# A change to a kernel

A Trainium2 kernel in raw Bass. Each change is traced through the code before it is run; then its result is given, and at the end why.

## The inputs

From the reference program:

~~~python
kernel_name = 'mk_macaron_d1_jaxref_r4_77af8a'
~~~

The reference program's inputs, by name, type and shape:

~~~text
L0_attn_hidden_states: float32 [8, 512, 256]
L0_attn_Wq: float32 [256, 256]
L0_attn_bq: float32 [256]
L0_attn_Wk: float32 [256, 256]
L0_attn_bk: float32 [256]
L0_attn_Wv: float32 [256, 256]
L0_attn_bv: float32 [256]
L0_attn_Wo: float32 [256, 256]
L0_attn_bo: float32 [256]
L0_attn_pos_bias: float32 [16, 128, 128]
L0_ffn_macro_w: float32 [256, 4]
L0_ffn_micro_w: float32 [4, 256, 2]
L0_ffn_gate_w: float32 [8, 256, 512]
L0_ffn_up_w: float32 [8, 256, 512]
L0_ffn_down_w: float32 [8, 512, 256]
~~~

## The kernel

This version passes the check below. Parts that the changes do not touch are left out, as marked.

~~~python
import concourse.bass as bass
from concourse import mybir
from contextlib import ExitStack
F32 = mybir.dt.float32
I32 = mybir.dt.int32
F16 = mybir.dt.float16
ALU = mybir.AluOpType
ACT = mybir.ActivationFunctionType
AX = mybir.AxisListType
P = 128
B, S, D = 8, 512, 256
T = B * S
NT = T // P
TB = S // P
DC = D // P
F = 512
FC = F // P
G, E = 4, 2
NEXP = G * E
NS = NT + G - 1
NR = G + NEXP
C_W, C_MEAN, C_RSTD, C_TOK, RW = D, D + 2, D + 3, D + 4, D + 5
CAP = T + P
SPARE = G * CAP
H, HD = 16, 16
W, STRIDE = 128, 64
NWIN = (S - W) // STRIDE + 1
HQ = 4
NQ = H // HQ
UNITS = NWIN * NQ
HS = 2 * HD
NB = 4
HC = P // HD
# ... lines 34 to 42 left out
H_SCALE = 2.0 ** 15 / (X_SCALE * W_SCALE * (2 * D) ** 2)
# ... lines 44 to 47 left out
SPLIT = (5, 6, 7)
OPEN = 1
NORM_STEPS, ROUTE_STEPS, TABLE_STEPS = 3, 21, 18
# ... lines 51 to 57 stand in the diff
        def sb(name, shape, dt=F32):
            return ctx.enter_context(nc.sbuf_tensor(name, shape, dt))
        def sem(name):
# ... lines 61 to 63 left out
        mid = nc.dram_tensor("mid", [T + (G + 1) * P, D], F32, kind="Internal").ap()
# ... lines 65 to 75 left out
        km = big[:, 0:H * S].rearrange("p (h s) -> p h s", h=H)
# ... lines 77 to 85 left out
        pads = sb("pads", [P, G + 1, RW])
        pads_i = pads[:].bitcast(I32)
        wr = sb("wr", [P, DC, NR])
# ... lines 89 to 108 left out
        place = sb("place", [P, TB, G])
# ... lines 110 to 133 left out
        yt = sb("yt", [P, D])
# ... lines 135 to 147 left out
        nbias = part(H, W)
        wq_s, wk_s, wv_s = part(DC, D), part(DC, D), part(DC, D)
        wo_s = part(DC, D)
        bv_s = part(D)
        bo_s = part(D)
        xb = part(TB, D)
        kt = part(DC, S)
        sbias = part(NB, HQ, W)
        prob = w_all[:, NMAT * CH:(NMAT + AHEAD) * CH].rearrange("p (u h k) -> p u h k", u=NB, h=HQ)
        qt = (part(DC, S), sb("qt1", [P, DC, S])[:])
        va = (part(NWIN, H, HS), sb("va1", [P, NWIN, H, HS])[:])
        pt_s = part(2, HQ * W)
        nmax = part(NB, HQ)
        rsum = part(2, H)
        rinv = part(H)
        rexp = part(H, HD)
        vsum = part(DC * W)
        qkb = part(3, DC)
        inv_count = part(NWIN)
# ... lines 167 to 174 stand in the diff
        wr_loaded, w_loaded, w_reloaded = sem("wr_loaded"), sem("w_loaded"), sem("w_reloaded")
        norm_step, var_ready, rstd_ready = sem("norm_step"), sem("var_ready"), sem("rstd_ready")
        xa_ready, xnt_psum, xnt_ready = sem("xa_ready"), sem("xnt_psum"), sem("xnt_ready")
        logits_done, ex_ready, route_step = sem("logits_done"), sem("ex_ready"), sem("route_step")
        oh_ready, rank_done, pos_ready = sem("oh_ready"), sem("rank_done"), sem("pos_ready")
# ... lines 180 to 194 left out
        proj_done, k_ready, q_ready, v_ready = sem("proj_done"), sem("k_ready"), sem("q_ready"), sem("v_ready")
        km_loaded = [sem("km_loaded0"), sem("km_loaded1")]
        s_done, sb_ready, p_ready = sem("s_done"), sem("sb_ready"), sem("p_ready")
        pt_psum, pt_ready, pv_done = sem("pt_psum"), sem("pt_ready"), sem("pv_done")
        rinv_ready, rexp_ready, rb_done, vsum_ready, ct_ready = (
            sem("rinv_ready"), sem("rexp_ready"), sem("rb_done"), sem("vsum_ready"), sem("ct_ready"))
        va_shifted, res_biased = sem("va_shifted"), sem("res_biased")
# ... lines 202 to 204 left out
        def prep_use(b):
            return b * 2 + (B - 2) if type(b) is not int or b > 1 else B + b
        def route_use(b):
            return b * 2 + (B + 3) if type(b) is not int or b < B - 2 else 2 * B + b
        def flat(v):
            return v.rearrange("p a d -> p (a d)")
        SIDE = {0: ("stats0",), 1: ("stats1",), 3: ("norm0",), 4: ("norm1",), 5: ("o0",), 6: ("o1", "add0"),
# ... lines 212 to 219 stand in the diff
        def steps(u, first_, last):
            return [s for s in SIDE.get(u, ()) if not (last if s in PREP else first_)]
        def ahead(b, u, last):
            if u + 2 < UNITS:
                return b, u + 2
            return None if last else (b + 1, u + 2 - UNITS)
# ... lines 226 to 240 left out
        def _(sp):
            for s in km_loaded:
                sp.sem_inc(s, OPEN)
            def load_x(r, par):
                sp.dma_start(rows_in(r, tiles)[:, :, 0:D], x_in[bass.ds(r, 1)].rearrange("a (t p) d -> p (a t) d", p=P)
# ... lines 246 to 256 left out
            for e in range(NEXP):
                for k, w, chunks in ((2 * e, gate_w, DC), (2 * e + 1, up_w, DC), (NGU + e, down_w, FC)):
                    sp.dma_start(w32(k).rearrange("p (c n) -> p c n", c=chunks),
# ... lines 260 to 269 stand in the diff
                    at_ = tile_start[0:1, bass.ds(j, 1)] if type(j) is not int else tile_start[0:1, j:j + 1]
                    row = sp.value_load(at_, min_val=0, max_val=SPARE)
                    dst = tiles[:, j, :] if type(j) is int else flat(tiles[:, bass.ds(j, 1), :])
                    sp.dma_start(dst, sorted_rows[bass.ds(row, P), :]).then_inc(xs_loaded, 16)
                def load_after(j):
                    sp.wait_ge(xs_loaded, (j + t0) * 16)
                    load(j)
                load(0)
                if n == 0:
                    sp.wait_ge(w_low, NMAT)
                    with sp.Fori(1, NGU + 1) as j:
                        load_after(j)
                        k = j - 1
                        sp.dma_start(saved[bass.ds(k, 1)].rearrange("a p n -> p (a n)"),
                                     w16[:, bass.ds(k * (2 * CH), 2 * CH)]).then_inc(w_saved, 16)
                with sp.Fori(1 if n else NGU + 1, NS) as j:
                    load_after(j)
            ffn(0)
# ... lines 288 to 298 left out
            def rows_of(b):
                if type(b) is int:
                    return mid[b * S:(b + 1) * S, :].rearrange("(t p) d -> p t d", p=P)
                return mid[bass.ds(b * S, S), :].rearrange("(t p) d -> p t d", p=P)
            def load_batch(b):
# ... lines 304 to 322 stand in the diff
                if not last:
                    sp.wait_ge(k_ready, b * DC + 2 * DC)
# ... lines 325 to 335 stand in the diff
            two_by_two(sp, batch)
            sp.wait_ge(stage_free, B - 1 + OPEN)
            sp.dma_start(stage[:, :, 0:D], rows_of(B - 1)).then_inc(res_loaded, 16)
            sp.wait_ge(res_ready, B * TB + OPEN)
# ... lines 340 to 343 left out
            ffn(1)
            sp.wait_ge(y_scattered, 16 * NS * 2)
        @block.gpsimd
        def _(pool):
            for v, c in ((ident, 0.0), (tri, 1.0), (ones, 1.0), (mhalf, -0.5), (pads, 0.0), (seen, 0.0)):
# ... lines 349 to 362 left out
            pool.iota(pads_i[:, :, C_TOK], pattern=[[P, G + 1]], base=T, channel_multiplier=1).then_inc(const_made, 1)
# ... lines 364 to 366 left out
            def scatter(r, k, rows, place_no, counted):
                pool.wait_ge(rstd_ready, k + 1)
                pool.wait_ge(pos_ready, r + 1)
# ... lines 370 to 373 left out
            def scatter_pads(n):
                pool.wait_ge(tables_ready, n + 1)
                for g in range(G):
                    pool.indirect_dma_start(sorted_rows, bass.IndirectOffsetOnAxis(ap=pad_pos[:, g:g + 1], axis=0),
                                            pads[:, g, :], None).then_inc(pads_scattered, 16)
            def ffn(n, dst):
                def put(j):
                    pool.wait_ge(y_ready, j + (n * NS + 1) + OPEN)
                    pool.sem_inc(scatter_open, 1)
                    pool.indirect_dma_start(dst, bass.IndirectOffsetOnAxis(ap=yidx[:, 0:1], axis=0),
                                            yt[:], None).then_inc(y_scattered, 16)
                    pool.wait_ge(y_scattered, (j + (n * NS + 1)) * 16)
                    pool.sem_inc(y_free, 1)
                with pool.Fori(0, NS) as j:
                    put(j)
            pool.sem_inc(y_free, OPEN)
            pool.sem_inc(stage_free, OPEN)
            power(0, ln_t[:, 5, :], rows_in(0, tiles)[:, :, C_RSTD])
            for r in range(B):
                if r < B - 1:
# ... lines 394 to 399 stand in the diff
                pool.memset(v, 0.0).then_inc(apads_made, 1)
            pool.memset(km[:], 0.0).then_inc(apads_made, 1)
            last_block = S // STRIDE - 1
            over = [(1 if k in (0, last_block) else 2) + (1 if k >= last_block - 1 else 0) for k in range(last_block + 1)]
            for n in range(NWIN):
                for half in range(2):
                    pool.wait_ge(*((icount_made, 2 * n + half) if n or half else (apads_made, 3)))
                    pool.memset(inv_count[half * STRIDE:(half + 1) * STRIDE, n:n + 1],
                                (2.0 if n == NWIN - 1 else 1.0) / over[n + half]).then_inc(icount_made, 1)
            pool.wait_ge(icount_made, 2 * NWIN)
            power(prep_use(0), ln_t[:, 5, :], ln_t[:, 4, :])
            pool.wait_ge(aw_loaded, 16 * ATTN_LOADS)
            def accumulate(b, par, n):
                pool.wait_ge(ct_ready, b * NWIN + (n + 1))
                pool.wait_ge(acc_done if n else ctx_zero, b * NWIN + n if n else b + 1)
                win = ctxt[par][:, :, n * STRIDE:n * STRIDE + W]
                pool.tensor_tensor(win, win, ct[:, (par + n) % 2], ALU.add).then_inc(acc_done, 1)
            def bias_residual(b):
                pool.wait_ge(res_loaded, (b + 1) * 16)
                pool.tensor_tensor(stage[:, :, 0:D], stage[:, :, 0:D],
                                   bo_s.unsqueeze(1).to_broadcast([P, TB, D]), ALU.add).then_inc(res_biased, 1)
            def batch(b, par, first_, last):
                if not last:
                    power(prep_use(b + 1), ln_t[:, 5, :], ln_t[:, 4, :])
                if not first_:
                    pool.wait_ge(o_done, (b - 1) * TB + OPEN)
                    pool.sem_inc(batch_open, 1)
                pool.memset(ctxt[par][:], 0.0).then_inc(ctx_zero, 1)
                if not first_:
                    bias_residual(b - 1)
                    accumulate(b - 1, 1 - par, NWIN - 1)
                for n in range(NWIN - 1):
                    accumulate(b, par, n)
                    if n == 1 and not first_:
                        power(route_use(b - 1), ln_t[:, 5, :], stage[:, :, C_RSTD])
                    if n == 4 and not first_:
                        scatter(b + (B - 1), route_use(b - 1), stage, B, scattered[1])
# ... lines 437 to 447 left out
        def _(act):
# ... lines 449 to 453 left out
            def copy_xnt(k, dst=xnt):
                for c in range(DC):
                    act.wait_ge(xnt_psum, k * DC + (c + 1 + OPEN))
                    nc.scalar.copy(dst[:, c, :], bank[6 + c][:]).then_inc(xnt_ready, 1)
            def exp_logits(r, lg):
                act.wait_ge(logits_done, r + 1)
                nc.scalar.activation(ex[:], lg[:, 0:TB * NR].rearrange("p (t r) -> p t r", r=NR),
                                     ACT.Exp, scale=-1.0).then_inc(ex_ready, 1)
            def ffn(n):
                t0 = n * NS
                def silu(j, e, first_=False):
                    act.wait_ge(gu_done, j * E + (t0 * E + e + 1))
                    if not first_:
                        act.wait_ge(h_ready, j * E + (t0 * E + e - 1))
                    nc.scalar.activation(sl[:, e], bank[2 * e][:], ACT.Silu, scale=back[:, 0:1]).then_inc(silu_done, 1)
                def high_xt(j):
                    act.wait_ge(xt_psum, j + (t0 + 1) + OPEN)
                    nc.scalar.activation(xt[:, 0], bank[7][:, 0:D].rearrange("p (c t) -> p c t", c=DC), ACT.Copy,
                                         scale=X_SCALE).then_inc(xt_high, 1)
                def high_ht(j, e):
                    act.wait_ge(ht_psum, j * E + (t0 * E + e + 1))
                    nc.scalar.copy(ht[:, e, 0], bank[4 + e][:]).then_inc(ht_high, 1)
                nc.scalar.preload_act_table(ACT.Silu)
                high_xt(0)
                silu(0, 0, True)
                high_xt(1)
                silu(0, 1, True)
                high_ht(0, 0)
                with act.Fori(1, NS - 1) as j:
                    silu(j, 0)
                    high_ht(j - 1, 1)
                    high_xt(j + 1)
                    silu(j, 1)
                    high_ht(j, 0)
                j = NS - 1
                silu(j, 0)
                high_ht(j - 1, 1)
                silu(j, 1)
                high_ht(j, 0)
                high_ht(j, 1)
            nc.scalar.preload_act_table(ACT.Exp)
            copy_xnt(0)
            with act.Fori(0, SPLIT[0]) as r:
                exp_logits(r, bank[2])
                copy_xnt(r + 1)
            act.wait_ge(scales_ready, 1)
            for r in SPLIT:
# ... lines 501 to 503 left out
                exp_logits(r, bank[2])
# ... lines 505 to 508 left out
            ffn(0)
            nc.scalar.preload_act_table(ACT.Exp)
            act.wait_ge(aw_loaded, 16 * ATTN_LOADS)
            nc.scalar.mul(qkb[:, 2, :], qkb[:, 0, :], -1.0 / HD ** 0.5).then_inc(qb_ready, 1)
            act.wait_ge(qb_ready, 1)
# ... lines 514 to 530 stand in the diff
                    act.wait_ge(sb_ready, b * UNITS + (u + 1))
                    if u >= NB or not first_:
                        act.wait_ge(pt_psum, b * UNITS + (u - NB + 1))
                    for h in range(HQ):
                        a = nc.scalar.activation(prob[:, u % NB, h], sbias[:, u % NB, h], ACT.Exp,
# ... lines 536 to 551 stand in the diff
                            copy_k(b + 1, int(s[-1]))
                        if s in ("copy_q0", "copy_q1"):
                            copy_q(b + 1, 1 - par, int(s[-1]))
            copy_xnt(prep_use(0))
            copy_k(0, 0)
            copy_k(0, 1)
# ... lines 558 to 566 stand in the diff
            for s in (xnt_psum, xt_psum, s_done, o_done):
                pe.sem_inc(s, OPEN)
            def transpose(dst, src):
                return nc.tensor.transpose(dst, src, ident[:])
            def turn_batch(k):
                pe.wait_ge(xa_ready, k * TB + TB)
# ... lines 573 to 576 left out
            def logits(r, k, lg, src=xnt):
                pe.wait_ge(xnt_ready, k * DC + DC)
                for t in range(TB):
                    for c in range(DC):
                        mm = nc.tensor.matmul(lg[:, t * NR:(t + 1) * NR], src[:, c, t * P:(t + 1) * P], wr[:, c, :],
                                              start=(c == 0), stop=(c == DC - 1))
                mm.then_inc(logits_done, 1)
            def rank(r, rk):
                pe.wait_ge(oh_ready, r + 1)
                nc.tensor.matmul(rk[:, 0:TB * G], tri[:], oh[:].rearrange("p t g -> p (t g)"), start=True, stop=False)
                nc.tensor.matmul(rk[:, 0:TB * G], ones[:], seen[:, 0:TB].rearrange("p t g -> p (t g)"),
                                 start=False, stop=True).then_inc(rank_done, 1)
            def ffn(n, tot):
# ... lines 590 to 599 left out
                def gate_up(j, g, e, first_=False):
# ... lines 601 to 603 left out
                    for w in range(2):
                        for i, (hx, hw, c) in enumerate(parts(DC)):
                            mm = nc.tensor.matmul(bank[2 * e + w][:], xt[:, hx, c, :],
                                                  flat(gu16[:, bass.ds(g * E + e, 1), w, hw, c, :]),
                                                  start=(i == 0), stop=(i == 3 * DC - 1))
                    mm.then_inc(gu_done, 1)
                def th(j, e):
                    pe.wait_ge(h_ready, j * E + (t0 * E + e + 1))
                    pe.wait_ge(ht_ready, j * E + (t0 * E + e - 1) + OPEN)
# ... lines 613 to 615 left out
                def down(j, g, e):
                    pe.wait_ge(ht_ready, j * E + (t0 * E + e + 1) + OPEN)
                    if e == 0:
                        pe.wait_ge(y_ready, j + t0 + OPEN)
                    for i, (hh, hw, f) in enumerate(parts(FC)):
                        mm = nc.tensor.matmul(bank[6][:, 0:D], ht[:, e, hh, f * P:(f + 1) * P],
                                              flat(d16[:, bass.ds(g * E + e, 1), hw, f, :]),
                                              start=(e == 0 and i == 0), stop=(e == E - 1 and i == 3 * FC - 1))
                    if e == E - 1:
                        mm.then_inc(d_done, 1)
# ... lines 626 to 670 left out
            with pe.Fori(SPLIT[0], B - 1) as r:
                logits(r, r, bank[2])
                turn_batch(r + 1)
                rank(r, bank[3])
            logits(B - 1, B - 1, bank[2])
            rank(B - 1, bank[3])
            ffn(0, bank[2])
            pe.wait_ge(aw_loaded, 16 * ATTN_LOADS)
            pe.wait_ge(apads_made, 3)
            def project(b, m, c, w):
                mm = nc.tensor.matmul(bank[6 + m][:], w[:, c, m * P:(m + 1) * P], xnt[:, c, :],
                                      start=(c == 0), stop=(c == DC - 1))
                if c == DC - 1:
                    mm.then_inc(proj_done, 1)
            def project_v(b, t):
                if t < 2:
                    pe.wait_ge(q_ready, b * DC + (t + 1))
                else:
                    pe.wait_ge(v_ready, b * TB + (t - 1))
                for c in range(DC):
                    mm = nc.tensor.matmul(bank[6 + t % 2][:, 0:D], xnt[:, c, t * P:(t + 1) * P], wv_s[:, c, :],
                                          start=(c == 0), stop=(c == DC - 1))
                mm.then_inc(proj_done, 1)
            def project_out(b, par, t, ready=None):
                if t == 0:
                    pe.wait_ge(acc_done, (b + 1) * NWIN)
                if ready:
                    pe.wait_ge(*ready)
                if t >= 2:
                    pe.wait_ge(res_ready, b * TB + (t - 1) + OPEN)
                for c in range(DC):
                    mm = nc.tensor.matmul(bank[6 + t % 2][:, 0:D], ctxt[par][:, c, t * P:(t + 1) * P], wo_s[:, c, :],
                                          start=(c == 0), stop=(c == DC - 1))
                mm.then_inc(o_done, 1)
# ... lines 705 to 714 stand in the diff
                                 qt[par][:, q * HQ // HC, n * STRIDE:n * STRIDE + W],
                                 km[:, q * HQ:(q + 1) * HQ, n * STRIDE:n * STRIDE + W],
                                 start=True, stop=True).then_inc(s_done, 1)
            def turn(b, u, early):
# ... lines 719 to 721 left out
                for h in range(HQ):
                    tr = transpose(bank[2 + u % 2][:, h * W:(h + 1) * W], prob[:, u % NB, h])
                tr.then_inc(pt_psum, 1)
            def values(b, par, u, first_):
                n, q = divmod(u, NQ)
                if u == 0:
# ... lines 728 to 748 stand in the diff
            def batch(b, par, first_, last):
                for u in range(UNITS):
                    if ahead(b, u, last):
                        b2, u2 = ahead(b, u, last)
                        scores(b2, par if u2 > u else 1 - par, u2, False)
                    turn(b, u, first_ and u < 2)
                    if u:
# ... lines 756 to 766 stand in the diff
                                pe.wait_ge(res_ready, b * TB + OPEN)
                            turn_batch(prep_use(b + 1))
                        if s[0] == "k":
                            m, c = int(s[1]), int(s[2])
                            if m == 0 and c == 0:
                                pe.wait_ge(xnt_ready, prep_use(b + 1) * DC + DC)
                            project(b + 1, m, c, wk_s)
                        if s[0] == "q":
# ... lines 775 to 784 stand in the diff
                            project_out(b - 1, 1 - par, t, (v_ready, b * TB + (TB - 1 + t)) if t < 2 else None)
                        if s == "turn_route":
                            pe.wait_ge(res_ready, b * TB + OPEN)
                            if not last:
# ... lines 789 to 797 stand in the diff
                for c in range(DC):
                    project(0, m, c, wk_s)
# ... lines 800 to 805 left out
            pe.wait_ge(v_ready, TB)
            scores(0, 0, 0, True)
# ... lines 808 to 821 stand in the diff
                dve.sem_inc(s, OPEN)
            class Chain:
                def __init__(self, name, start):
# ... lines 825 to 836 left out
            def norm_stats(k, src, mean):
                step = Chain(norm_step, k * NORM_STEPS)
                for t in range(TB):
                    if t == TB // 2:
                        yield
                    i = nc.vector.bn_stats(stats[:, t, :], src[:, t, 0:D])
# ... lines 843 to 849 left out
                step(nc.vector.tensor_scalar(v, v, 1.0 / D, LN_EPS, ALU.mult, ALU.add))
                assert step.n == NORM_STEPS
                nc.vector.tensor_tensor(var, v, dd, ALU.add).then_inc(var_ready, 1)
            def normalise(k, src, mean, rstd, half=None):
                dve.wait_ge(rstd_ready, k + 1)
                dve.wait_ge(xnt_psum, k * DC + OPEN)
                for t in range(TB) if half is None else range(half * TB // 2, (half + 1) * TB // 2):
                    nc.vector.tensor_scalar(xa[:, t, :], src[:, t, 0:D], mean[:, t:t + 1], rstd[:, t:t + 1],
                                            ALU.subtract, ALU.mult).then_inc(xa_ready, 1)
# ... lines 859 to 864 left out
            def choose(r, rows):
                step = Chain(route_step, r * ROUTE_STEPS)
                dve.wait_ge(ex_ready, r + 1)
# ... lines 868 to 894 left out
            def find_place(r, place_no, rk, step):
                dve.wait_ge(rank_done, r + 1)
                step(nc.vector.tensor_tensor(place[:], rk[:, 0:TB * G].rearrange("p (t g) -> p t g", g=G),
                                             bc(gcap[:], 1, [P, TB, G]), ALU.add))
                step(nc.vector.tensor_tensor(place[:], place[:], oh[:], ALU.mult))
                step(nc.vector.tensor_reduce(posf[:], place[:], AX.X, ALU.add))
                assert step.n == ROUTE_STEPS - 1, step.n
                dst = pos[:, place_no] if type(place_no) is int else flat(pos[:, bass.ds(place_no, 1)])
                step(nc.vector.tensor_copy(dst, posf[:]))
                dve.sem_inc(pos_ready, 1)
            def tables(n, tot):
                step = Chain(table_step, n * TABLE_STEPS)
                dve.wait_ge(totals_done, n + 1)
                step(nc.vector.tensor_scalar(tot_i[:, 0], tot[:, 0:G], float(P - 1), None, ALU.add))
                step(nc.vector.tensor_single_scalar(tot_i[:, 1], tot_i[:, 0], 7, ALU.arith_shift_right))
                nc.vector.memset(base[:, 0:1], 0.0)
                nc.vector.scalar_tensor_tensor(out=padf[:], in0=tot[:, 0:G], scalar=part_no[:], in1=gcap[:],
                                               op0=ALU.add, op1=ALU.add)
                step(nc.vector.tensor_copy(need[:], tot_i[:, 1]))
                nc.vector.tensor_copy(pad_pos[:], padf[:])
                nc.vector.tensor_scalar(jump[:], need[:], -float(P), float(CAP), ALU.mult, ALU.add)
                for g in range(G):
                    step(nc.vector.tensor_tensor(base[:, g + 1:g + 2], base[:, g:g + 1], need[:, g:g + 1], ALU.add))
                grp, row, a, c = (tt[:, i, :] for i in range(4))
                nc.vector.tensor_scalar(grp, tile_no[:], base[:, 1:2], None, ALU.is_ge)
                step(nc.vector.tensor_scalar(row, tile_no[:], float(P), None, ALU.mult))
                for g in range(1, G):
                    if g > 1:
                        nc.vector.tensor_scalar(a, tile_no[:], base[:, g:g + 1], None, ALU.is_ge)
                    step(nc.vector.tensor_scalar(c, tile_no[:], base[:, g:g + 1], jump[:, g - 1:g], ALU.is_ge, ALU.mult))
                    if g > 1:
                        nc.vector.tensor_tensor(grp, grp, a, ALU.add)
                    step(nc.vector.tensor_tensor(row, row, c, ALU.add))
                nc.vector.tensor_scalar(a, tile_no[:], base[:, G:G + 1], None, ALU.is_ge)
                step(nc.vector.tensor_scalar(c, row, -1.0, float(SPARE), ALU.mult, ALU.add))
                step(nc.vector.tensor_tensor(c, c, a, ALU.mult))
                step(nc.vector.tensor_tensor(row, row, c, ALU.add))
                nc.vector.tensor_copy(tile_group[:], grp)
                nc.vector.memset(seen[:, TB], 0.0)
                step(nc.vector.tensor_copy(tile_start[:], row))
                assert step.n == TABLE_STEPS, step.n
                dve.sem_inc(tables_ready, 1)
            def ffn(n):
# ... lines 938 to 942 left out
                def norm_tile(j):
                    dve.wait_ge(xs_loaded, (j + (t0 + 1)) * 16)
                    dve.wait_ge(xt_psum, j + t0 + OPEN)
# ... lines 946 to 968 left out
                def finish(j):
                    dve.wait_ge(d_done, j + (t0 + 1))
                    dve.wait_ge(y_free, j + t0 + OPEN)
# ... lines 972 to 1056 left out
            whole(norm_stats(prep_use(0), xb, mean_b[:]))
            normalise(prep_use(0), xb, mean_b[:], ln_t[:, 4, :])
# ... lines 1059 to 1061 left out
            dve.wait_ge(icount_made, 2 * NWIN)
            def copy_v(b, par, t):
                def pairs(v):
                    return v.rearrange("p (a e i) -> p a e i", e=2, i=HD)
                dve.wait_ge(proj_done, b * NPROJ + (2 * DC + t + 1))
                dst = va[par][:, 2 * t].rearrange("p (a b) (f i) -> p a (b f) i", b=2, i=HD)[:, :, 0:4:3, :]
                nc.vector.tensor_tensor(dst, pairs(bank[6 + t % 2][:, 0:D]), pairs(bv_s), ALU.add).then_inc(v_ready, 1)
            def biased(b, u, early=False):
                dve.wait_ge(s_done, b * UNITS + (u + 1) + OPEN)
# ... lines 1071 to 1073 left out
                for h in range(HQ):
                    i = nc.vector.tensor_tensor_reduce(out=sbias[:, u % NB, h], in0=bank[u % 2][:, h * W:(h + 1) * W],
                                                       in1=nbias[:, (u % NQ) * HQ + h], scale=1.0, scalar=BIG,
# ... lines 1077 to 1083 left out
            def inverse(b, par, n, early=False):
                dve.wait_ge(p_ready, b * UNITS + (n + 1) * NQ)
                nc.vector.reciprocal(rinv, rsum[:, (par + n) % 2]).then_inc(rinv_ready, 1)
                dve.wait_ge(rinv_ready, b * NWIN + (n + 1))
                if not early:
                    dve.wait_ge(rb_done, b * NWIN + n)
                nc.vector.tensor_scalar(rexp[:], bc(rinv, 2, [P, H, HD]), inv_count[:, n:n + 1], None,
                                        ALU.mult).then_inc(rexp_ready, 1)
            def weigh(b, par, n, early=False):
                dve.wait_ge(rb_done, b * NWIN + (n + 1))
# ... lines 1094 to 1100 stand in the diff
                dve.wait_ge(o_done, b * TB + (t + 1) + OPEN)
                nc.vector.tensor_tensor(stage[:, t, 0:D], bank[6 + t % 2][:, 0:D], stage[:, t, 0:D],
                                        ALU.add).then_inc(res_ready, 1)
            def batch(b, par, first_, last):
                step = None
                for u in range(UNITS):
                    if ahead(b, u, last):
                        b2, u2 = ahead(b, u, last)
                        biased(b2, u2, first_ and 2 <= u2 < NB)
                    copy_pt(b, u, first_ and u < 2)
                    n = u // NQ - 1
                    if u % NQ == 0:
                        if n >= 0:
# ... lines 1114 to 1120 stand in the diff
                            weigh(b - 1, 1 - par, NWIN - 1)
                    for s in steps(u, first_, last):
                        if s == "stats0":
                            dve.wait_ge(xb_loaded, (b + 2) * 16)
                            norm = norm_stats(prep_use(b + 1), xb, mean_b[:])
                            next(norm)
                        if s == "r_stats0":
                            dve.wait_ge(res_ready, b * TB + OPEN)
                            r_norm = stats_route(route_use(b - 1), stage, stage_i, (b - 1) * TB)
# ... lines 1130 to 1134 left out
                        if s in ("norm0", "norm1"):
                            normalise(prep_use(b + 1), xb, mean_b[:], ln_t[:, 4, :], int(s[-1]))
                        if s in ("r_norm0", "r_norm1"):
                            norm_route(route_use(b - 1), stage, int(s[-1]))
                        if s in ("copy_v0", "copy_v1", "copy_v2", "copy_v3"):
# ... lines 1140 to 1142 left out
                        if s == "choose0":
                            parts = choose(b + (B - 1), stage)
# ... lines 1145 to 1151 stand in the diff
            biased(0, 1, True)
            two_by_two(dve, batch)
            inverse(B - 1, 1, NWIN - 1)
            weigh(B - 1, 1, NWIN - 1)
            for t in range(TB):
                add_residual(B - 1, t)
            dve.wait_ge(res_ready, B * TB + OPEN)
# ... lines 1159 to 1166 stand in the diff
        'L0_ffn_up_w', 'L0_ffn_down_w']
def kernel(**inputs):
# ... lines 1169 to 1178 left out
    args.append(nc.dram_tensor("out_0", (T + (G + 1) * P, D), F32, kind="ExternalOutput").ap())
    macaron_kernel(nc, *args)
    r = _run(nc, [arrays], core_ids=[0])
    return r.results[0]["out_0"][:T].reshape(B, S, D)
~~~

## The check

Each version is built for the chip and then run in the instruction-level simulator with its race detector on. The run must end, and the outputs must be finite and agree with the reference within bounds. A version can fail by a data race, a semaphore race, a deadlock, NaN or inf, wrong values, a read of memory that it has not written, or a refusal by the build. The simulator fills memory that was never written with NaN and refuses most reads of bytes that still belong to an earlier tile. The race detector takes semaphore waits and drains, with what follows from them, as order. Queue order serves between TensorE's matmuls and transposes, except in the row-tile case below; on another engine it does not order a compute instruction's write after an earlier compute instruction's read, whatever the distance. It also counts as data races, when nothing orders them, two engines on one PSUM bank and 32-partition quadrant, reads included; two matmuls from different row tiles of one tiling mode into one bank and quadrant; and two Pool instructions in which different Q7 cores both read or both write the same 16 partitions, the cores being counted from each operand's start partition. A wait on an engine's compute instruction covers its earlier compute instructions. Most reads of SBUF or PSUM bytes last written under another tensor's name are refused, padding included.

## Change 1, to the kernel above

~~~diff
--- before.py
+++ after.py
@@ -51,7 +51,7 @@
 CONSTS = 6 + 2 * G + 3 + 3
 NPROJ = 2 * DC + TB
 ATTN_LOADS = 9
-SHIFTS = NWIN - 1
+SHIFTS = 2
 def macaron_kernel(nc, x_in, Wq, bq, Wk, bk, Wv, bv, Wo, bo, pos_bias, macro_w, micro_w, gate_w, up_w, down_w, out):
     ctx = ExitStack()
     with ctx:
@@ -167,8 +167,6 @@
         ct = sb("ct", [P, 2, DC, W])
         ctxt = (sb("ctxt0", [P, DC, S]), sb("ctxt1", [P, DC, S]))
         bank = [ctx.enter_context(nc.psum_tensor(f"bank{i}", [P, 512], F32)) for i in range(8)]
-        lg2 = bank[5][:, DC * W:DC * W + TB * NR]
-        rk2 = bank[5][:, DC * W + TB * NR:DC * W + TB * (NR + G)]
         xnt_r = sl
         const_made, spare_written = sem("const_made"), sem("spare_written")
         x_loaded = [sem("x_loaded0"), sem("x_loaded1")]
@@ -212,8 +210,8 @@
                 7: ("o2", "add1"), 8: ("o3", "add2"), 9: ("turn_prep", "add3"), 10: ("copy_prep", "r_stats0"),
                 11: ("k00", "r_stats1"), 12: ("k01", "copy_k0"), 13: ("k10", "r_norm0"), 14: ("k11", "copy_k1", "r_norm1"),
                 15: ("turn_route",), 16: ("copy_route",), 17: ("logits", "q00"), 18: ("q01", "copy_q0", "choose0"),
-                19: ("q10", "choose1"), 20: ("q11", "copy_q1", "choose2", "rank"), 21: ("v0", "choose3"),
-                22: ("v1", "copy_v0"), 23: ("v2", "copy_v1", "place"), 24: ("v3", "copy_v2"), 25: ("copy_v3",)}
+                19: ("q10", "choose1"), 20: ("q11", "copy_q1", "rank", "choose2"), 21: ("choose3", "place"),
+                22: ("v0",), 23: ("v1", "copy_v0"), 24: ("v2", "copy_v1"), 25: ("v3", "copy_v2"), 26: ("copy_v3",)}
         PREP = ("stats0", "stats1", "norm0", "norm1", "turn_prep", "copy_prep", "k00", "k01", "k10", "k11", "copy_k0",
                 "copy_k1", "q00", "q01", "q10", "q11", "copy_q0", "copy_q1", "v0", "v1", "v2", "v3",
                 "copy_v0", "copy_v1", "copy_v2", "copy_v3")
@@ -260,10 +258,11 @@
                                   w[e].rearrange("(c p) n -> p c n", p=P)).then_inc(w_loaded, 16)
             sp.wait_ge(const_made, CONSTS)
             sp.dma_start(sorted_rows[SPARE:SPARE + P, :], pads[:, G, :]).then_inc(spare_written, 16)
+            sp.dma_start(mid[T:T + (G + 1) * P, :].rearrange("(g p) d -> p g d", p=P), pads[:, :, 0:D]).then_inc(spare_written, 16)
             def ffn(n):
                 t0 = n * NS
                 sp.wait_ge(tables_ready, n + 1)
-                sp.wait_ge(spare_written, 16)
+                sp.wait_ge(spare_written, 32)
                 sp.wait_ge(scattered[n], 16 * TB * B)
                 sp.wait_ge(pads_scattered, 16 * G * (n + 1))
                 def load(j):
@@ -304,19 +303,16 @@
                 sp.dma_start(xb, rows_of(b)).then_inc(xb_loaded, 16)
             def mask_keys(b, half):
                 cols = slice(half * S // 2, (half + 1) * S // 2)
-                for h in range(H):
-                    r = HD * (h % HC)
-                    sp.dma_start(km[r:r + HD, h, cols], kt[r:r + HD, h // HC, cols]).then_inc(km_loaded[half], 16)
+                km2 = km.rearrange("p (c h) s -> p c h s", c=DC)
+                for h in range(HC):
+                    r = HD * h
+                    sp.dma_start(km2[r:r + HD, :, h, cols], kt[r:r + HD, :, cols]).then_inc(km_loaded[half], 16)
             def shift_values(b, par):
                 sp.wait_ge(v_ready, b * TB + TB)
                 v = va[par]
-                for n in range(1, NWIN, 2):
-                    sp.dma_start(v[0:STRIDE, n], v[STRIDE:W, n - 1]).then_inc(va_shifted, 16)
-                    sp.dma_start(v[STRIDE:W, n], v[0:STRIDE, n + 1]).then_inc(va_shifted, 16)
+                sp.dma_start(v[0:STRIDE, 1:NWIN:2], v[STRIDE:W, 0:NWIN - 1:2]).then_inc(va_shifted, 16)
+                sp.dma_start(v[STRIDE:W, 1:NWIN:2], v[0:STRIDE, 2:NWIN:2]).then_inc(va_shifted, 16)
             def batch(b, par, first_, last):
-                if not last:
-                    sp.wait_ge(xa_ready, (prep_use(b) + 1) * TB)
-                    load_batch(b + 1)
                 if not first_:
                     sp.wait_ge(stage_free, b - 1 + OPEN)
                     sp.dma_start(stage[:, :, 0:D], rows_of(b - 1)).then_inc(res_loaded, 16)
@@ -325,11 +321,14 @@
                     sp.wait_ge(s_done, b * UNITS + 4 * NQ + OPEN)
                     mask_keys(b + 1, 0)
                     shift_values(b + 1, 1 - par)
+                    sp.wait_ge(xa_ready, (prep_use(b + 1) + 1) * TB)
+                    load_batch(b + 2)
                     sp.wait_ge(s_done, b * UNITS + UNITS + OPEN)
                     mask_keys(b + 1, 1)
             sp.wait_ge(y_scattered, 16 * NS)
             load_batch(0)
             sp.wait_ge(k_ready, DC)
+            load_batch(1)
             mask_keys(0, 0)
             mask_keys(0, 1)
             shift_values(0, 0)
@@ -394,6 +393,7 @@
                     power(r + 1, ln_t[:, 5, :], rows_in(r + 1, tiles)[:, :, C_RSTD])
                 scatter(r, r, rows_in(r, tiles), r, scattered[0])
             scatter_pads(0)
+            pool.wait_ge(spare_written, 32)
             ffn(0, mid)
             pool.wait_ge(w_saved, 16 * NGU)
             for v in va:
@@ -514,17 +514,17 @@
             def copy_k(b, m):
                 act.wait_ge(proj_done, b * NPROJ + (m + 1))
                 if m == 0:
-                    act.wait_ge(km_loaded[1], b * (16 * H) + OPEN)
+                    act.wait_ge(km_loaded[1], b * (16 * HC) + OPEN)
                 nc.scalar.activation(kt[:, m, :], bank[6 + m][:], ACT.Identity, bias=qkb[:, 1, m:m + 1]).then_inc(k_ready, 1)
             def copy_q(b, par, m):
                 act.wait_ge(proj_done, b * NPROJ + (DC + m + 1))
                 nc.scalar.activation(qt[par][:, m, :], bank[6 + m][:], ACT.Identity, bias=qkb[:, 2, m:m + 1],
                                      scale=-1.0 / HD ** 0.5).then_inc(q_ready, 1)
-            def copy_values(b, n):
+            def copy_values(b, par, n):
                 act.wait_ge(pv_done, b * UNITS + (n + 1) * NQ)
                 if n or type(b) is not int or b:
                     act.wait_ge(ct_ready, b * NWIN + n)
-                nc.scalar.copy(vsum, bank[4][:, 0:DC * W]).then_inc(vsum_ready, 1)
+                nc.scalar.copy(vsum, bank[4 + (par + n) % 2][:, 0:DC * W]).then_inc(vsum_ready, 1)
             def batch(b, par, first_, last):
                 for u in range(UNITS):
                     n, q = divmod(u, NQ)
@@ -536,16 +536,16 @@
                                                  bias=nmax[:, u % NB, h:h + 1], scale=-1.0,
                                                  accum_out=rsum[:, (par + n) % 2, q * HQ + h:q * HQ + h + 1])
                     a.then_inc(p_ready, 1)
-                    if q == 1:
+                    if q == 3:
                         if n:
-                            copy_values(b, n - 1)
+                            copy_values(b, par, n - 1)
                         elif not first_:
-                            copy_values(b - 1, NWIN - 1)
-                    for s in steps(u, first_, last):
+                            copy_values(b - 1, 1 - par, NWIN - 1)
+                    for s in steps(u - 2, first_, last):
                         if s == "copy_route":
                             copy_xnt(route_use(b - 1), xnt_r)
                         if s == "logits":
-                            exp_logits(b + (B - 1), lg2)
+                            exp_logits(b + (B - 1), bank[7])
                         if s == "copy_prep":
                             copy_xnt(prep_use(b + 1))
                         if s in ("copy_k0", "copy_k1"):
@@ -558,9 +558,9 @@
             copy_q(0, 0, 0)
             copy_q(0, 0, 1)
             two_by_two(act, batch)
-            copy_values(B - 1, NWIN - 1)
+            copy_values(B - 1, 1, NWIN - 1)
             copy_xnt(route_use(B - 1), xnt_r)
-            exp_logits(2 * B - 1, lg2)
+            exp_logits(2 * B - 1, bank[7])
             ffn(1)
         @block.tensor
         def _(pe):
@@ -705,10 +705,10 @@
             def scores(b, par, u, early):
                 n, q = divmod(u, NQ)
                 if u == 0:
-                    pe.wait_ge(km_loaded[0], (b + 1) * (16 * H) + OPEN)
+                    pe.wait_ge(km_loaded[0], (b + 1) * (16 * HC) + OPEN)
                     pe.wait_ge(q_ready, (b + 1) * DC)
                 if u == 3 * NQ:
-                    pe.wait_ge(km_loaded[1], (b + 1) * (16 * H) + OPEN)
+                    pe.wait_ge(km_loaded[1], (b + 1) * (16 * HC) + OPEN)
                 if not early:
                     pe.wait_ge(sb_ready, b * UNITS + (u - 1))
                 nc.tensor.matmul(bank[u % 2][:].rearrange("p (h k) -> p h k", h=HQ),
@@ -728,21 +728,20 @@
                     pe.wait_ge(v_ready, (b + 1) * TB)
                 if u == NQ:
                     pe.wait_ge(va_shifted, (b + 1) * (16 * SHIFTS))
-                if q == 0 and (n or not first_):
-                    pe.wait_ge(vsum_ready, b * NWIN + n)
+                if q == 0 and (n >= 2 or not first_):
+                    pe.wait_ge(ct_ready, b * NWIN + (n - 1))
                 pe.wait_ge(pt_ready, b * UNITS + (u + 1))
                 for h in range(HQ):
                     m, pair = divmod((q * HQ + h) // 2, HC // 2)
-                    mm = nc.tensor.matmul(bank[4][HS * pair:HS * (pair + 1), m * W:(m + 1) * W],
+                    mm = nc.tensor.matmul(bank[4 + (par + n) % 2][HS * pair:HS * (pair + 1), m * W:(m + 1) * W],
                                           va[par][:, n, q * HQ + h, :], pt_s[:, u % 2, h * W:(h + 1) * W],
                                           start=(h % 2 == 0), stop=(h % 2 == 1))
                 mm.then_inc(pv_done, 1)
-            def factors(b, n, first_=False):
+            def factors(b, par, n):
                 pe.wait_ge(rexp_ready, b * NWIN + (n + 1))
-                if n or not first_:
-                    pe.wait_ge(ct_ready, b * NWIN + n)
+                pe.wait_ge(vsum_ready, b * NWIN + (n + 1))
                 for m in range(DC):
-                    mm = nc.tensor.matmul(bank[5][:, m * W:(m + 1) * W],
+                    mm = nc.tensor.matmul(bank[4 + (par + n) % 2][:, (DC + m) * W:(DC + m + 1) * W],
                                           rexp[:, m * HC:(m + 1) * HC, :].rearrange("p h i -> p (h i)"), ident[:],
                                           start=True, stop=True)
                 mm.then_inc(rb_done, 1)
@@ -756,11 +755,11 @@
                         values(b, par, u - 1, first_)
                     elif not first_:
                         values(b - 1, 1 - par, UNITS - 1, False)
-                    if u % NQ == 1:
+                    if u % NQ == 2:
                         if u > NQ:
-                            factors(b, u // NQ - 1, first_)
+                            factors(b, par, u // NQ - 1)
                         elif not first_:
-                            factors(b - 1, NWIN - 1)
+                            factors(b - 1, 1 - par, NWIN - 1)
                     for s in steps(u, first_, last):
                         if s == "turn_prep":
                             if not first_:
@@ -775,10 +774,15 @@
                             m, c = int(s[1]), int(s[2])
                             if c == 0:
                                 pe.wait_ge(k_ready, b * DC + (DC + m + 1))
-                                if m == 0 and not first_:
-                                    pe.wait_ge(xnt_ready, route_use(b - 1) * DC + DC)
+                                if not first_:
+                                    if m == 0:
+                                        pe.wait_ge(xnt_ready, route_use(b - 1) * DC + DC)
+                                    else:
+                                        pe.wait_ge(ex_ready, b + B)
                             project(b + 1, m, c, wq_s)
                         if s in ("v0", "v1", "v2", "v3"):
+                            if s == "v0" and not first_:
+                                pe.wait_ge(pos_ready, b + B)
                             project_v(b + 1, int(s[1]))
                         if s in ("o0", "o1", "o2", "o3"):
                             t = int(s[1])
@@ -789,9 +793,11 @@
                                 pe.wait_ge(k_ready, b * DC + 2 * DC)
                             turn_batch(route_use(b - 1))
                         if s == "logits":
-                            logits(b + (B - 1), route_use(b - 1), lg2, xnt_r)
+                            logits(b + (B - 1), route_use(b - 1), bank[7], xnt_r)
                         if s == "rank":
-                            rank(b + (B - 1), rk2)
+                            if not last:
+                                pe.wait_ge(q_ready, b * DC + (DC + 1))
+                            rank(b + (B - 1), bank[6])
             turn_batch(prep_use(0))
             pe.wait_ge(xnt_ready, prep_use(0) * DC + DC)
             for m in range(DC):
@@ -808,14 +814,14 @@
             scores(0, 0, 1, True)
             two_by_two(pe, batch)
             values(B - 1, 1, UNITS - 1, False)
-            factors(B - 1, NWIN - 1)
+            factors(B - 1, 1, NWIN - 1)
             for t in range(TB):
                 project_out(B - 1, 1, t, (xnt_ready, route_use(B - 2) * DC + DC) if t < 2 else None)
             pe.wait_ge(res_ready, B * TB + OPEN)
             turn_batch(route_use(B - 1))
-            logits(2 * B - 1, route_use(B - 1), lg2, xnt_r)
-            rank(2 * B - 1, rk2)
-            ffn(1, bank[6])
+            logits(2 * B - 1, route_use(B - 1), bank[7], xnt_r)
+            rank(2 * B - 1, bank[6])
+            ffn(1, bank[7])
         @block.vector
         def _(dve):
             for s in (ht_ready, y_ready, res_ready):
@@ -1094,7 +1100,7 @@
                 dve.wait_ge(vsum_ready, b * NWIN + (n + 1))
                 if not early:
                     dve.wait_ge(acc_done, b * NWIN + (n - 1))
-                nc.vector.tensor_tensor(ct[:, (par + n) % 2], bank[5][:, 0:DC * W].rearrange("p (c k) -> p c k", c=DC),
+                nc.vector.tensor_tensor(ct[:, (par + n) % 2], bank[4 + (par + n) % 2][:, DC * W:2 * DC * W].rearrange("p (c k) -> p c k", c=DC),
                                         vsum.rearrange("p (c k) -> p c k", c=DC), ALU.mult).then_inc(ct_ready, 1)
             def add_residual(b, t):
                 dve.wait_ge(res_biased, b + 1)
@@ -1114,7 +1120,7 @@
                             inverse(b, par, n, first_ and n == 0)
                         elif not first_:
                             inverse(b - 1, 1 - par, NWIN - 1)
-                    if u % NQ == 2:
+                    if u % NQ == 3:
                         if n >= 0:
                             weigh(b, par, n, first_ and n < 2)
                         elif not first_:
@@ -1145,7 +1151,7 @@
                         if s in ("choose0", "choose1", "choose2", "choose3"):
                             step = next(parts)
                         if s == "place":
-                            find_place(b + (B - 1), B, rk2, step)
+                            find_place(b + (B - 1), B, bank[6], step)
             for t in range(TB):
                 copy_v(0, 0, t)
             biased(0, 0, True)
@@ -1159,8 +1165,8 @@
             whole(stats_route(route_use(B - 1), stage, stage_i, (B - 1) * TB))
             norm_route(route_use(B - 1), stage)
             step = whole(choose(2 * B - 1, stage))
-            find_place(2 * B - 1, B, rk2, step)
-            tables(1, bank[6])
+            find_place(2 * B - 1, B, bank[6], step)
+            tables(1, bank[7])
             ffn(1)
 _INS = ['L0_attn_hidden_states', 'L0_attn_Wq', 'L0_attn_bq', 'L0_attn_Wk', 'L0_attn_bk', 'L0_attn_Wv', 'L0_attn_bv',
         'L0_attn_Wo', 'L0_attn_bo', 'L0_attn_pos_bias', 'L0_ffn_macro_w', 'L0_ffn_micro_w', 'L0_ffn_gate_w',
~~~

### Trace

1. Diff, in order.
- `SHIFTS` goes 6 to 2. `lg2`/`rk2` in bank 5 are removed.
- `SIDE` moves rank, place and v0..v3.
- A new DMA writes `pads` to `mid[T:...]`; the `spare_written` waits become 32.
- `mask_keys` issues HC DMAs per half and `shift_values` issues 2.
- `load_batch` moves to `load_batch(b + 2)`, plus `load_batch(1)` up front.
- Pool waits on `spare_written`. ACT runs `steps(u - 2)` and `copy_values` at q == 3.
- Values and factors alternate banks 4/5 by `(par + n) % 2`. Factors move to u%4 == 2 and weigh to u%4 == 3.
- Logits go to bank 7, rank to bank 6, and the second totals to bank 7.

2. Constants: NWIN = (512-128)/64+1 = 7, UNITS = 28, HC = 8, DC = 2. Shift: `1:NWIN:2` is 1,3,5; `0:NWIN - 1:2` is 0,2,4; `2:NWIN:2` is 2,4,6. This gives the old pairs in two DMAs, 32 per batch, matching `16 * SHIFTS`. `copy_v` writes windows 0,2,4,6 and v_ready is awaited first.

3. Masked keys: `km2` splits head c*8+h, and the source `kt[r:r+HD, :, cols]` is [16,2,256], as is the destination. Partitions step in dim 0 only. Eight DMAs give 128 per half, and all three waits use 16*HC. The count is consistent.

4. Banks 4/5. Window n writes columns 0:256 of bank X, and ACT copies them (vsum_ready). `factors` waits vsum_ready and writes 256:512, then DVE weighs after rb_done. Is X reused too early? `values` at q == 0 waits `b * NWIN + (n - 1)`, so windows up to n-2 are done. For n=0 of batch b, that is window 5 of b-1, whose parity is (1-par)+5 = par. For n=1 it is window 6, parity 1-par. Each accumulation pair runs start then stop back to back on one quadrant, so the PSUM page's warning about another group's start clearing bits does not bite.

5. Does the later schedule close a cycle? Take middle n=4. PE u=14 factors(window 2) waits ACT's copy at u=15. ACT exp unit 15 needs sb_ready from DVE u=13, which needs scores issued at PE u=13. ACT's earlier side work reaches only steps(12). The copy needs pv_done through unit 11 (PE u=12) and ct of window 1 (DVE u=11). DVE u=15 weigh follows. No cycle. At n=0, factors of the previous window 6 at u=2 wait on ACT u=3, with the same margins.

6. Side steps. PE u=11 k00 needs ACT u=12, fed by DVE u=10. PE u=15 turn_route needs ACT u=16, fed by DVE u=14. PE u=17 logits needs ACT u=18. PE u=19 q10 waits `ex_ready, b + B`, which exp_logits of r=b+B-1 gives at ACT u=19. Rank at u=20 waits q_ready 2b+3, copy_q0 at ACT u=20. v0 at u=22 waits pos_ready b+B, set at DVE u=21. v2 at 24 needs DVE 23; v3 at 25 needs DVE 24. All resolve; the inner parts of `choose` are left out, but rank stays at 20 with choose2.

7. Banks 6/7. Logits into 7 follow xnt_ready of the route copy; q10 into 7 waits ex_ready. Rank into 6 follows copy_q0; v0 into 6 waits pos_ready. At the tail, totals in bank 7 follow rank, which waited oh_ready and thus ex_ready. The later transposes into bank 7 follow DVE's `norm_tile`, after `tables` with its step chain.

8. SP order in batch b: half-0 masks, then shift (v_ready, DVE u=26), then xa_ready, then load. PE scores(b+1,0) at u=26 needs only half 0, issued before the shift. DVE's next stats0 needs the load, issued after its own u=26. No deadlock.

9. The xb loads. Loads 0 and 1 come up front, and load 1 follows k_ready 2, so use 0 has read xb. `load_batch(b + 2)` waits `(prep_use(b + 1) + 1) * TB`; at b=0 that is 10*4 = 40, uses 0..9. The overwrite is ordered. For b=6, `last` is false, so load_batch(8) runs. Rows 4096:4608 are inside mid's 4736 rows, and the new pads DMA writes them. Pool waits 32 before scattering to mid, and SP waits y_scattered before reading. No unwritten read.

10. Who waits for that ninth load? It brings xb_loaded to 144. The printed wait `xb_loaded, (b + 2) * 16` peaks at b=6 with 128; stats0 is in PREP and is skipped when last. The old program issued eight loads in all, so no unchanged hidden wait can ask for 144 without hanging the passing version. The ninth write to xb has no awaited completion.

11. Is xb memory used again? Pool waits `w_saved, 16 * NGU` before zeroing the `va` parts, and SP saves `w16[...]` for k below NGU. The part buffers therefore overlay the saved gate/up weights. With 16 matrices of 1024 words the area is 16384 words. xb starts after 2048+3*512+512+256+256 = 4608 words if nbias is first, and ends near 5632; all the parts sum to about 15000. ffn(1) needs those weights back: `w_reloaded` exists and the reload lies in left-out lines near 340-343, whose exact form is not visible.

12. Could something else order load 8 before the reload? Both are SP DMAs. The DMA page says completion is not FIFO per issuing engine and that two DMAs through one engine are not ordered; only the full completion count orders them. Waits on res_loaded or km_loaded[1] cover other transfers. Time separates the two widely, but that is no semaphore edge. PE's later gate/up reads of those words are equally unordered with the ninth write.

13. Weighing: banks, counts and the schedule close. The ninth prefetch into xb, never awaited, is the one open access, and it meets the weight reload as write against write. The values should be right in practice, so the race detector would be what objects. The doubt is the unseen reload and `part` lines. The forecast is a data race on xb's bytes.

Verdict before the run: it fails with a data race (chance of passing: 35 in 100).

### Result

The version passed the check.

## Why change 1 passed

A near version failed with a data race:

~~~text
PsumBankConflict: PSUM bank conflict (core 0): Activation READ(bank4) and the earlier PE WRITE(bank4) both use PSUM bank 4, partitions 0-31, and nothing orders them: the earlier instruction is PE instruction #2251 and engine Activation is only synchronized with PE instructions through #2245.
Prior Instruction I-3424 :  PE Matmult out=[dt.float32@bank4_set+256:[[512, 32], [1, 128]]] in=[dt.float32@w_all_set+13440:[[26624, 128], [1, 128]], dt.float32@w_all_set+10272:[[26624, 128], [1, 32]]] start_tensor_calc=False stop_tensor_calc=True tile_size=(128, 32) tile_position=(0, 0) 
[cut]
~~~

From that version to this one (the hunks that bear on the fault; 9 others are left out):

~~~diff
--- before.py
+++ after.py
@@ -527,6 +525,5 @@
                 if n or type(b) is not int or b:
                     act.wait_ge(ct_ready, b * NWIN + n)
-                h = (par + n) % 2 * DC * W
-                nc.scalar.copy(vsum, bank[4][:, h:h + DC * W]).then_inc(vsum_ready, 1)
+                nc.scalar.copy(vsum, bank[4 + (par + n) % 2][:, 0:DC * W]).then_inc(vsum_ready, 1)
             def batch(b, par, first_, last):
                 for u in range(UNITS):
@@ -733,19 +730,17 @@
                     pe.wait_ge(va_shifted, (b + 1) * (16 * SHIFTS))
                 if q == 0 and (n >= 2 or not first_):
-                    pe.wait_ge(vsum_ready, b * NWIN + n - 1)
+                    pe.wait_ge(ct_ready, b * NWIN + (n - 1))
                 pe.wait_ge(pt_ready, b * UNITS + (u + 1))
                 for h in range(HQ):
                     m, pair = divmod((q * HQ + h) // 2, HC // 2)
-                    col = ((par + n) % 2 * DC + m) * W
-                    mm = nc.tensor.matmul(bank[4][HS * pair:HS * (pair + 1), col:col + W],
+                    mm = nc.tensor.matmul(bank[4 + (par + n) % 2][HS * pair:HS * (pair + 1), m * W:(m + 1) * W],
                                           va[par][:, n, q * HQ + h, :], pt_s[:, u % 2, h * W:(h + 1) * W],
                                           start=(h % 2 == 0), stop=(h % 2 == 1))
                 mm.then_inc(pv_done, 1)
-            def factors(b, n, first_=False):
+            def factors(b, par, n):
                 pe.wait_ge(rexp_ready, b * NWIN + (n + 1))
-                if n or not first_:
-                    pe.wait_ge(ct_ready, b * NWIN + n)
+                pe.wait_ge(vsum_ready, b * NWIN + (n + 1))
                 for m in range(DC):
-                    mm = nc.tensor.matmul(bank[5][:, m * W:(m + 1) * W],
+                    mm = nc.tensor.matmul(bank[4 + (par + n) % 2][:, (DC + m) * W:(DC + m + 1) * W],
                                           rexp[:, m * HC:(m + 1) * HC, :].rearrange("p h i -> p (h i)"), ident[:],
                                           start=True, stop=True)
@@ -780,8 +775,13 @@
                             if c == 0:
                                 pe.wait_ge(k_ready, b * DC + (DC + m + 1))
-                                if m == 0 and not first_:
-                                    pe.wait_ge(xnt_ready, route_use(b - 1) * DC + DC)
+                                if not first_:
+                                    if m == 0:
+                                        pe.wait_ge(xnt_ready, route_use(b - 1) * DC + DC)
+                                    else:
+                                        pe.wait_ge(ex_ready, b + B)
                             project(b + 1, m, c, wq_s)
                         if s in ("v0", "v1", "v2", "v3"):
+                            if s == "v0" and not first_:
+                                pe.wait_ge(pos_ready, b + B)
                             project_v(b + 1, int(s[1]))
                         if s in ("o0", "o1", "o2", "o3"):
@@ -794,7 +794,9 @@
                             turn_batch(route_use(b - 1))
                         if s == "logits":
-                            logits(b + (B - 1), route_use(b - 1), lg2, xnt_r)
+                            logits(b + (B - 1), route_use(b - 1), bank[7], xnt_r)
                         if s == "rank":
-                            rank(b + (B - 1), rk2)
+                            if not last:
+                                pe.wait_ge(q_ready, b * DC + (DC + 1))
+                            rank(b + (B - 1), bank[6])
             turn_batch(prep_use(0))
             pe.wait_ge(xnt_ready, prep_use(0) * DC + DC)
@@ -1099,5 +1101,5 @@
                 if not early:
                     dve.wait_ge(acc_done, b * NWIN + (n - 1))
-                nc.vector.tensor_tensor(ct[:, (par + n) % 2], bank[5][:, 0:DC * W].rearrange("p (c k) -> p c k", c=DC),
+                nc.vector.tensor_tensor(ct[:, (par + n) % 2], bank[4 + (par + n) % 2][:, DC * W:2 * DC * W].rearrange("p (c k) -> p c k", c=DC),
                                         vsum.rearrange("p (c k) -> p c k", c=DC), ALU.mult).then_inc(ct_ready, 1)
             def add_residual(b, t):
~~~

The likeliest break is the PSUM handover between windows: PE fills window n+1 while ACT still copies window n. Here both sides use `bank[4 + (par + n) % 2]`, so neighbouring windows are in different banks. Inside one bank, `factors` waits for `vsum_ready` at `b * NWIN + (n + 1)` before writing columns 256:512, and DVE's `weigh` waits for `rb_done`. Window n returns to the bank of n-2 only after `pe.wait_ge(ct_ready, b * NWIN + (n - 1))`, hence after that window's copy and weigh.

The near version alternated halves of bank 4 through `col = ((par + n) % 2 * DC + m) * W`, and its wait of `b * NWIN + n - 1` on `vsum_ready`, skipped altogether for windows 0 and 1 of the first batch, left the previous window's copy free to run. Its message shows a PE write at `bank4_set+256`, and the `w_all` offsets fit window 1, head 1. The unordered ACT read is likely `copy_values` of window 0. Disjoint columns do not help: the check and the PSUM page both judge by bank and 32-partition quadrant, and the page reports a real hardware error for such a pair.

Logits and rank, moved to banks 7 and 6, are guarded by `ex_ready`, the `q_ready` wait and `pos_ready`.

The trace in hindsight. The forecast was wrong. Step 12 failed, and step 13 rested on it. It said that waits on `res_loaded` "cover other transfers", so the ninth load of `xb` stayed unordered. The load is real: 2 plus 7 gives 9. But the skill's HWDGE ordering passage says that a semaphore increment lands only after every earlier write from that SDMA engine. Both the `xb` load and the later `sp.dma_start(stage[:, :, 0:D], rows_of(B - 1))` span 128 partitions, so all 16 engines. The full `res_loaded` count therefore covers the earlier load. Pool waits for it in `bias_residual`, DVE waits for `res_biased`, and SP waits for `res_ready` at `B * TB + OPEN`. The check's text also says that a wait on an engine's compute instruction covers its earlier compute instructions. Step 10's "no awaited completion" is false for the same reason.

Step 4 closed reuse two windows later, but never asked about ACT's copy against PE's next window, the hazard of the near version. Its facts on the alternating banks do answer it. Step 5 mislabels its example: units 14 and 15 belong to n=3, not n=4. Its unit numbers, and the finding of no cycle, stand.

To carry over. When a prefetch has no waiter of its own, check whether a later awaited DMA on the same queue uses every SDMA engine the prefetch used. When a PSUM accumulator is double-buffered across engines, put the two buffers in different banks, or order the read against the next write.
